# A change to a kernel

A Trainium2 kernel in raw Bass. Each change is traced through the code before it is run; then its result is given, and at the end why.

## The inputs

The reference program's inputs, by name, type and shape:

~~~text
L0_attn_x: float32 [2, 1024, 256]
L0_attn_Wq: float32 [256, 2048]
L0_attn_Wk: float32 [256, 512]
L0_attn_Wv: float32 [256, 512]
L0_attn_Wo: float32 [2048, 256]
L0_attn_head_scale: float32 [1, 16, 1, 1]
L0_ffn_gamma: float32 [256]
L0_ffn_beta: float32 [256]
L0_ffn_mu: float32 [256, 16, 128]
L0_ffn_scale: float32 [1]
L0_ffn_W1: float32 [16, 256, 64]
L0_ffn_b1: float32 [16, 64]
L0_ffn_W2: float32 [16, 64, 256]
L0_ffn_b2: float32 [16, 256]
~~~

## The kernel

This version passes the check below. Parts that the changes do not touch are left out, as marked.

~~~python
from collections import Counter
from contextlib import ExitStack
import concourse.bass as bass
import numpy as np
from concourse import mybir
F32 = mybir.dt.float32
F32R = mybir.dt.float32r
BF16 = mybir.dt.bfloat16
ALU = mybir.AluOpType
ACT = mybir.ActivationFunctionType
AX_X = mybir.AxisListType.X
P = 128
BANK = 512
LN_EPS = 1e-5
L2_EPS = 1e-12
HIDDEN = -(2.0 ** 120)
PARTS = ((0, 0), (0, 1), (1, 0))
def plan_attention(sequences, heads, groups):
    plan, deferred, later = [], [], []
    total, share = sequences * heads, heads // groups
    tiles = [(w, p) for w in range(4) for p in range(w + 1)]
    flow = [(H, w, p) for H in range(total) for w, p in tiles]
    def settle():
        plan.extend(deferred)
        deferred[:] = later
        later.clear()
    def weights(who, n):
        plan.append((f"load_q{n % 2}" if who == "q" else f"load_{who}", n))
        if who == "k":
            plan.append(("scale_k", n))
        plan.extend([("weights_hi", who, n), ("weights_lo", who, n)])
    def out_weights(H):
        plan.extend([(kind, H) for kind in ("load_o", "scale_out", "out_hi", "out_lo")])
    def rope(who, n):
        plan.append(("project", who, n))
        deferred.extend([(kind, who, n) for kind in ("take", "swap", "times_cos", "times_sin", "rope_add")])
    def split_rope(who, n):
        plan.extend([("rope_hi", who, n), ("rope_lo", who, n)])
    def top(H, i):
        plan.extend([("scores", H, i), ("max", H, i)])
        deferred.append(("exp", H, i))
    def weigh(H, w, p):
        plan.append(("weigh", H, w, p))
        if p == w:
            deferred.extend([("invert", H, w), ("mixed_hi", H, w), ("mixed_lo", H, w)])
    def output(H, w):
        plan.extend([("output", H, w), ("add_output", H, w)])
    def turn_x(b, c):
        plan.extend([("turn_x", b, c), ("xT_hi", b, c), ("xT_lo", b, c)])
# ... lines 50 to 67 left out
    for step, (H, w, p) in enumerate(flow):
        n = step % len(tiles)
        following, ahead = H + 1 < total, H + 2 < total
# ... lines 71 to 114 left out
def attention(nc, y_sb, kept_1, mu_loaded, mu_d, x_d, wq_d, wk_d, wv_d, wo_d, head_scale_d, cos_d, sin_d, ident_d, hidden_d):
    B, N, D = x_d.shape
    DH = P
    HEADS = wq_d.shape[1] // DH
    GROUPS = wk_d.shape[1] // DH
    SHARE = HEADS // GROUPS
    TILES = N // P
    KT = D // P
    SCALE = DH ** -0.5
    PAIR = 2 * P
    assert TILES == 8 and KT == 2
    plan = plan_attention(B, HEADS, GROUPS)
    kinds, at = {}, {}
    for item in plan:
        at[item] = kinds.get(item[0], 0)
        kinds[item[0]] = at[item] + 1
    def count(kind, *which):
        return at[(kind, *which)] + 1
    HELD = 3
    QUERIES = 2
    BANKS = {"turn_x": 2, "project": 2, "turn_v": 2, "output": 1}
    def banks_of(item):
        return (2 if item[2] >= 4 else 1) if item[0] == "scores" else BANKS[item[0]]
    ring_at, ring_before, held, place = {}, {}, {}, 0
    for item in plan:
# ... lines 140 to 153 left out
    with ExitStack() as ctx:
        def sb(name, shape, dt=F32):
            return ctx.enter_context(nc.sbuf_tensor(name, shape, dt))
        def psum(name, shape, dt=F32):
            return ctx.enter_context(nc.psum_tensor(name, shape, dt))
        def sem(name):
            return ctx.enter_context(nc.semaphore(name))
# ... lines 161 to 182 left out
        hidden = sb("hidden", [P, P])
        hidden_b = sb("hidden_b", [P, P], BF16)
        head_scale = sb("head_scale", [P, HEADS])
        unit = sb("unit", [P, 2])
# ... lines 187 to 192 left out
        done = {kind: sem(f"{kind}_done") for kind in kinds}
# ... lines 194 to 196 left out
        def wait_stage(engine, kind, *which):
            if (kind, *which) in at:
                engine.wait_ge(done[kind], count(kind, *which))
        def ring_cols(item, start, width):
            lo = ring_at[item] * BANK + start
            return ring[:, lo:lo + width]
        def sequence(who, n):
            return n // (HEADS if who == "q" else GROUPS)
        def columns(who, n):
            first = n % (HEADS if who == "q" else GROUPS) * DH
            return slice(first, first + DH)
        def column(one, like):
            return one.rearrange("p (a b) -> p a b", b=1).broadcast_to(list(like.shape))
        def width_of(w, p):
            return 3 * P if p == w else 4 * P
# ... lines 212 to 249 left out
        def _(pe):
            pe.wait_ge(consts_ready, 2)
            def free_ring(item):
                for kind, *which in ring_before[item]:
                    if kind == "turn_x":
                        pe.wait_ge(done["xT_lo"], count("xT_lo", *which))
                    if kind == "project":
                        pe.wait_ge(done["take"], count("take", *which))
                    if kind == "turn_v":
                        pe.wait_ge(done["v_lo"], count("v_lo", *which))
                    if kind == "scores":
                        pe.wait_ge(done["exp"], count("exp", *which))
                    if kind == "output":
                        pe.wait_ge(done["add_output"], count("add_output", *which))
            for item in plan:
# ... lines 265 to 293 left out
                if kind == "scores":
                    H, i = which
                    G = H // SHARE
# ... lines 297 to 456 left out
                        last = nc.vector.scalar_tensor_tensor(y_row, ring_cols(("output", H, w), t * D, D), inv_sum[:, H % 2, i:i + 1],
                                                              y_row, ALU.mult, ALU.add)
                    last.then_inc(done[kind], 1)
        @block.gpsimd
        def _(pool):
# ... lines 462 to 465 left out
            for kind, *which in plan:
# ... lines 467 to 506 left out
                if kind == "times_cos":
                    pool.wait_ge(done["take"], count("take", who, n))
                    pool.wait_ge(tables_loaded, 3 * 16)
                    if order >= 2:
                        pool.wait_ge(done["rope_lo"], count("rope_lo", *ropes[order - 2]))
                    nc.gpsimd.tensor_tensor(part, taken[:, :], cos_sb[:, :], ALU.mult).then_inc(done[kind], 1)
                if kind == "times_sin":
                    pool.wait_ge(done["swap"], 32 * count("swap", who, n))
                    nc.gpsimd.tensor_tensor(rotated[:, :], rotated[:, :], sin_sb[:, :], ALU.mult).then_inc(done[kind], 1)
                if kind == "rope_add":
                    pool.wait_ge(done["times_cos"], count("times_cos", who, n))
                    pool.wait_ge(done["times_sin"], count("times_sin", who, n))
                    nc.gpsimd.tensor_tensor(part, part, rotated[:, :], ALU.add).then_inc(done[kind], 1)
                if kind == "rope_lo":
                    dst = kT[:, n % 2] if who == "k" else qT[:, n % QUERIES]
                    pool.wait_ge(done["rope_hi"], count("rope_hi", who, n))
                    nc.gpsimd.tensor_tensor(dst[:, 1, :], part, dst[:, 0, :].bitcast(F32), ALU.subtract).then_inc(done[kind], 1)
def plan_experts(sequences, experts, tiles):
    plan = []
    total, pairs = sequences * experts, tiles // 2
    add = plan.append
    def moments(b, ts):
        plan.extend([("stats", b, t) for t in ts])
    def deviations(b):
        plan.extend([(kind, b) for kind in ("vary", "std_1", "inv_1", "std_2", "inv_2")])
    def rows(which, b, j):
        if which == "a":
            plan.extend([("normal", b, j), ("gamma", b, which, j), ("affine", b, which, j), ("squares", b, j)])
        elif b:
            plan.extend([("gamma", b, which, j), ("affine", b, which, j)])
    def units(b, j):
        plan.extend([("unit", b, j), ("turn_unit", b, j), ("unit_hi", b, j), ("unit_lo", b, j)])
    def lengths(b):
        plan.extend([("length", b), ("inv_length", b)])
    def split_rows(b, j):
        plan.extend([("rows_hi", b, j), ("rows_lo", b, j)])
    def logits(g):
        plan.extend([("logits", g), ("top", g), ("exp", g), ("keep", g), ("run", g)])
    def turn(g):
        for half in range(2):
            plan.extend([("turn", g, half), ("turned_hi", g, half), ("turned_lo", g, half)])
    def weigh(v, k):
        plan.extend([("shift", v, k), ("weight", v, k), ("weight_hi", v, k), ("weight_lo", v, k)])
    def output(v, k):
        plan.extend([("output", v, k), ("slot_hi", v, k), ("slot_lo", v, k)])
    def spread(v, ts):
        for t in ts:
            plan.extend([("spread", v, t), ("combine", v, t)])
            if v % 4 == 3:
                plan.extend([("finish", v // 4, t), ("stats_3", v // 4, t)])
    add(("mu_hi", 0))
    add(("mu_lo", 0))
    moments(0, range(tiles))
    for i in range(4):
        plan.extend([("mu_squares", i), ("mu_sums", i)])
    deviations(0)
    plan.extend([("mu_norms",), ("mu_inv",)])
    for j in range(pairs):
        rows("a", 0, j)
    lengths(0)
    for j in range(pairs):
        units(0, j)
    logits(0)
    for j in range(pairs):
        split_rows(0, j)
    for i in range(1, 4):
        plan.extend([("mu_hi", i), ("mu_lo", i)])
    for s in range(total + 4):
        u, j = divmod(s, 4)
        v = u - 1
        live = s < total
        if j == 3 and live:
            plan.extend([("peaks", u, 0), ("peaks", u, 1), ("peak", u, 0), ("peak", u, 1)])
            if u % 4:
                plan.extend([("fade", u), ("faded", u)])
        if s and s - 1 < total:
            plan.extend([("gather", s - 1), ("gathered", s - 1)])
        if live:
            turn(s)
        if v >= 0:
            if j == 0:
                weigh(v, 0)
            if j == 1:
                output(v, 0)
                output(v, 1)
            if j == 2:
                spread(v, (0, 1))
            if j == 3:
                spread(v, (4, 5))
        if s and s - 1 < total:
            plan.extend([("turn_gathered", s - 1), ("take", s - 1)])
        if s + 1 < total:
            logits(s + 1)
        if v >= 0:
            if j == 0:
                weigh(v, 1)
                plan.extend([("hidden", v, 0), ("hidden", v, 1), ("gelu", v, 0), ("gelu", v, 1)])
                weigh(v, 2)
                weigh(v, 3)
            if j == 1:
                output(v, 2)
                output(v, 3)
            if j == 2:
                spread(v, (2, 3))
        if j == 3 and live:
            for half in range(2):
                plan.extend([("wide", u, half), ("widened_b" if half else "widened_a", u)])
        if v >= 0 and j == 3:
            spread(v, (6, 7))
            if v % 4 == 3:
                plan.extend([("std_3", v // 4), ("normal_3", v // 4)])
        if sequences > 1:
            if s in (1, 2, 3, 4):
                moments(1, (2 * (s - 1), 2 * (s - 1) + 1))
            if s == 5:
                deviations(1)
            if s in (6, 7, 8, 9):
                rows("a", 1, s - 6)
            if s == 10:
                lengths(1)
            if s == 13:
                rows("b", 1, 0)
                rows("b", 1, 1)
            if s == 14:
                for k in range(pairs):
                    units(1, k)
                    if k + 2 < pairs:
                        rows("b", 1, k + 2)
            if s == 15:
                rows("c", 1, 0)
                rows("c", 1, 1)
            if s == 16:
                for k in range(pairs):
                    split_rows(1, k)
                    if k + 2 < pairs:
                        rows("c", 1, k + 2)
    return plan
def soft_experts(nc, y_sb, kept_1, mu_loaded, gamma_d, beta_d, mu_d, scale_d, w1_d, b1_d, w2_d, b2_d, ident_d, out_d):
    B, N, D = out_d.shape
    _, E, S = mu_d.shape
    H = w1_d.shape[2]
    TILES = N // P
    KT = D // P
    ES = E * S
    UNIT = 4
    UNITS = B * E // UNIT
    PER = E // UNIT
    WIDE = D + 2
    assert S == P and KT == 2 and E == 16 and TILES == 8
    plan = plan_experts(B, E, TILES)
    kinds, at = {}, {}
    for item in plan:
        at[item] = kinds.get(item[0], 0)
        kinds[item[0]] = at[item] + 1
    def count(kind, *which):
        return at[(kind, *which)] + 1
    SMALL = ("gather", "turn_gathered", "hidden", "output")
    TURNED = ("turn", "turn_unit", "peaks", "wide")
    small_fills = [item for item in plan if item[0] in SMALL]
    small_at = {item: n for n, item in enumerate(small_fills)}
# ... lines 667 to 670 left out
    with ExitStack() as ctx:
        def sb(name, shape, dt=F32):
            return ctx.enter_context(nc.sbuf_tensor(f"ffn_{name}", shape, dt))
        def psum(name, shape, dt=F32):
            return ctx.enter_context(nc.psum_tensor(f"ffn_{name}", shape, dt))
        def sem(name):
            return ctx.enter_context(nc.semaphore(f"ffn_{name}"))
        mu = sb("mu", [P, 2, KT, ES], F32R)
        rowsT = sb("rowsT", [P, 2, KT, N], F32R)
        rows = sb("rows", [P, 2, TILES, D], F32R)
# ... lines 681 to 683 left out
        slots = sb("slots", [P, 2, UNIT, WIDE], F32R)
        dispatch = sb("dispatch", [P, 2, TILES, S], F32R)
        exps = sb("exps", [P, N])
        scaled = sb("scaled", [P, 2, D])
        gathered = sb("gathered", [P, KT, UNIT, S])
        hidden = sb("hidden_h", [P, UNIT, S])
        w1_sb = sb("w1_sb", [P, KT, UNIT, H])
        w2_sb = sb("w2_sb", [P, UNIT, D])
        run = sb("run", [P, N])
# ... lines 693 to 695 left out
        b1_sb = sb("b1_sb", [H, E])
        gamma = sb("gamma", [P, D])
# ... lines 698 to 705 left out
        inv_1 = sb("inv_1", [P, B, TILES])
        inv_2 = sb("inv_2", [P, B, TILES])
# ... lines 708 to 712 left out
        total = sb("total", [P, 2])
        inv_total = sb("inv_total", [P, 2])
        peak = sb("peak", [P, 2, TILES])
        fade = sb("fade", [P, 2, TILES])
# ... lines 717 to 719 left out
        small = psum("small", [P, 2, BANK])
        spread_ps = psum("spread", [P, 2, BANK])
        done = {kind: sem(f"{kind}_done") for kind in kinds}
# ... lines 723 to 726 left out
        squares = mixed[:, :, :].rearrange("p t d -> p (t d)")
        first_rows = kept_0[:, 2:4, :].rearrange("p k (t d) -> p (k t) d", d=D)
        first_units = kept_0[:, 0:2, :].rearrange("p k (t d) -> p (k t) d", d=D)
        def chunk(i):
            return slice(i * BANK, (i + 1) * BANK)
        def square_chunk(i):
            return squares[:, i % 2 * N:(i % 2 + 1) * N].rearrange("p (c n) -> p c n", c=KT)
        def y_row(b, t, n=1):
            return y_sb[:, b * TILES + t:b * TILES + t + n, :]
        def flat(tile):
            return tile.rearrange("p t d -> p (t d)")
        def rows_at(b, which, j):
            if b == 0:
                return first_rows[:, 2 * j:2 * j + 2, :]
            return later[:, later_at["gamma", b, which, j] % 2]
        def units_at(b, j):
            return first_units[:, 2 * j:2 * j + 2, :] if b == 0 else rows_at(b, "b", j)
        def small_at_item(item):
            return small[:, small_at[item] % 2, 0:D]
        def turned_at_item(item):
            return turned[:, turned_at[item] % 2, :]
        block = ctx.enter_context(nc.Block())
        @block.sync
        def _(sp):
            sp.dma_start(ident[:, :], ident_d).then_inc(consts_loaded, 16)
            sp.dma_start(gamma[:, :], gamma_d.rearrange("(a d) -> a d", a=1).broadcast_to([P, D])).then_inc(consts_loaded, 16)
            sp.dma_start(beta[:, :], beta_d.rearrange("(a d) -> a d", a=1).broadcast_to([P, D])).then_inc(consts_loaded, 16)
            sp.dma_start(scale[:, :], scale_d.rearrange("(a d) -> a d", a=1).broadcast_to([P, 1])).then_inc(consts_loaded, 16)
            sp.dma_start(b1_sb[:, :], b1_d.rearrange("e h -> h e"), allow_slow_non_contiguous=True).then_inc(consts_loaded, 16)
            def load_weights(v):
                e = v % PER * UNIT
                if v:
                    sp.wait_ge(done["hidden"], count("hidden", v - 1, 1))
                for c in range(KT):
                    sp.dma_start(w1_sb[:, c], w1_d[e:e + UNIT, c * P:(c + 1) * P, :].rearrange("e p h -> p e h")).then_inc(w1_loaded, 16)
                if v:
                    sp.wait_ge(done["output"], count("output", v - 1, UNIT - 1))
                sp.dma_start(w2_sb[0:H], w2_d[e:e + UNIT].rearrange("e h d -> h e d")).then_inc(w2_loaded, 16)
                sp.dma_start(w2_sb[H:H + 1], b2_d[e:e + UNIT].rearrange("(a e) d -> a e d", a=1)).then_inc(w2_loaded, 16)
            load_weights(0)
            for v in range(1, UNITS):
                load_weights(v)
                if v % PER == 2 and v > PER:
                    sp.wait_ge(done["normal_3"], v // PER)
                    sp.dma_start(out_d[v // PER - 1].rearrange("(t p) d -> p t d", p=P),
                                 y_sb[:, (v // PER - 1) * TILES:v // PER * TILES, :]).then_inc(stored, 16)
            sp.wait_ge(done["normal_3"], B)
            sp.dma_start(out_d[B - 1].rearrange("(t p) d -> p t d", p=P), y_sb[:, (B - 1) * TILES:B * TILES, :]).then_inc(stored, 16)
            sp.wait_ge(stored, 16 * B)
        @block.tensor
        def _(pe):
# ... lines 778 to 780 left out
            def free_small(item):
                n = small_at[item]
                if n >= 2:
                    kind, *which = small_fills[n - 2]
                    if kind == "gather":
                        pe.wait_ge(done["gathered"], count("gathered", *which))
                    if kind == "turn_gathered":
                        pe.wait_ge(done["take"], count("take", *which))
                    if kind == "hidden":
                        pe.wait_ge(done["gelu"], count("gelu", *which))
                    if kind == "output":
                        pe.wait_ge(done["slot_lo"], count("slot_lo", *which))
                else:
                    pe.wait_ge(done["mu_norms"], 1)
# ... lines 795 to 808 left out
            for item in plan:
# ... lines 810 to 843 left out
                if kind == "turn":
                    g, half = which
                    pe.wait_ge(done["exp"], g + 1)
                    free_turned(item)
                    for t in range(4):
# ... lines 849 to 851 left out
                if kind == "gather":
                    (g,) = which
                    pe.wait_ge(done["turned_lo"], count("turned_lo", g, 1))
                    if g % E == 0:
                        pe.wait_ge(done["rows_lo"], count("rows_lo", g // E, TILES // 2 - 1))
                    free_small(item)
                    for t in range(TILES):
                        for n, (a, m) in enumerate(PARTS):
                            last = nc.tensor.matmul(small_at_item(item), dispatch[:, a, t, :], rows[:, m, t, :],
                                                    start=t == 0 and n == 0, stop=t == TILES - 1 and n == 2)
                    last.then_inc(done[kind], 1)
                if kind == "turn_gathered":
                    (g,) = which
                    pe.wait_ge(done["gathered"], g + 1)
                    free_small(item)
                    for c in range(KT):
# ... lines 868 to 870 left out
                if kind == "hidden":
                    v, pair = which
                    pe.wait_ge(done["take"], count("take", v * UNIT + 2 * pair + 1))
                    pe.wait_ge(w1_loaded, (v + 1) * KT * 16)
                    free_small(item)
                    for k in range(2):
                        for c in range(KT):
                            last = nc.tensor.matmul(small_at_item(item)[0:H, k * S:(k + 1) * S], w1_sb[:, c, 2 * pair + k, :],
                                                    gathered[:, c, 2 * pair + k, :], start=c == 0, stop=c == KT - 1)
                    last.then_inc(done[kind], 1)
                if kind == "output":
                    v, k = which
                    pe.wait_ge(done["gelu"], count("gelu", v, k // 2))
                    pe.wait_ge(w2_loaded, (v + 1) * 32)
                    free_small(item)
                    nc.tensor.matmul(small_at_item(item), hidden[0:H + 1, k, :], w2_sb[0:H + 1, k, :], start=True, stop=True
                                     ).then_inc(done[kind], 1)
                if kind == "peaks":
                    v, half = which
                    pe.wait_ge(done["run"], (v + 1) * UNIT)
                    free_turned(item)
                    for t in range(4):
# ... lines 893 to 895 left out
                if kind == "wide":
                    v, half = which
                    pe.wait_ge(done["peak"], count("peak", v, half))
                    free_turned(item)
                    for t in range(4):
# ... lines 901 to 903 left out
                if kind == "spread":
                    v, t = which
                    if t == 0:
                        pe.wait_ge(done["weight_lo"], count("weight_lo", v, UNIT - 1))
                        pe.wait_ge(done["slot_lo"], count("slot_lo", v, UNIT - 1))
                        pe.wait_ge(slot_ones_ready, 2)
                    if count(kind, *which) > 2:
                        pe.wait_ge(done["combine"], count(kind, *which) - 2)
                    for k in range(UNIT):
                        for n, (a, m) in enumerate(PARTS):
# ... lines 914 to 917 left out
        def _(act):
            act.wait_ge(mu_loaded, 16)
            for item in plan:
# ... lines 921 to 990 left out
                if kind == "turned_hi":
                    g, half = which
                    act.wait_ge(done["turn"], count("turn", g, half))
                    if g:
                        act.wait_ge(done["gather"], g)
                    nc.scalar.activation(flat(dispatch[:, 0, 4 * half:4 * half + 4, :]), turned_at_item(("turn", g, half)), ACT.Copy
                                         ).then_inc(done[kind], 1)
                if kind == "take":
                    (g,) = which
                    v, k = divmod(g, UNIT)
                    act.wait_ge(done["turn_gathered"], g + 1)
                    if v:
                        act.wait_ge(done["hidden"], count("hidden", v - 1, k // 2))
                    nc.scalar.activation(gathered[:, :, k, :], small_at_item(("turn_gathered", g)).rearrange("p (c n) -> p c n", c=KT),
                                         ACT.Copy).then_inc(done[kind], 1)
                if kind == "gelu":
                    v, pair = which
                    act.wait_ge(done["hidden"], count("hidden", v, pair))
                    if v:
                        act.wait_ge(done["output"], count("output", v - 1, 2 * pair + 1))
                    for k in range(2):
                        e = v % PER * UNIT + 2 * pair + k
                        last = nc.scalar.activation(hidden[0:H, 2 * pair + k, :],
                                                    small_at_item(("hidden", v, pair))[0:H, k * S:(k + 1) * S], ACT.Gelu,
                                                    bias=b1_sb[:, e:e + 1])
                    last.then_inc(done[kind], 1)
                if kind == "slot_hi":
                    v, k = which
                    act.wait_ge(done["output"], count("output", v, k))
                    if v:
                        act.wait_ge(done["spread"], count("spread", v - 1, TILES - 1))
                    nc.scalar.activation(slots[:, 0, k, 0:D], small_at_item(("output", v, k)), ACT.Copy).then_inc(done[kind], 1)
                if kind == "faded":
                    (v,) = which
                    act.wait_ge(done["fade"], count("fade", v))
                    nc.scalar.activation(fade[:, v % 2, :], fade[:, v % 2, :], ACT.Exp).then_inc(done[kind], 1)
                if kind == "widened_a":
                    (v,) = which
                    act.wait_ge(done["wide"], count("wide", v, 0))
                    if v:
                        act.wait_ge(done["shift"], v * UNIT)
                    nc.scalar.activation(peak_wide[:, 0:BANK], turned_at_item(("wide", v, 0)), ACT.Copy).then_inc(done[kind], 1)
                if kind == "weight":
                    v, k = which
                    act.wait_ge(done["shift"], count("shift", v, k))
                    nc.scalar.activation(kept[v % 2][:, k, :], kept[v % 2][:, k, :], ACT.Exp).then_inc(done[kind], 1)
                if kind == "weight_hi":
# ... lines 1038 to 1043 left out
        def _(dve):
            steps = [0]
            def step(instruction):
                instruction.then_inc(dve_step, 1)
                steps[0] += 1
            def settle():
                dve.wait_ge(dve_step, steps[0])
# ... lines 1051 to 1054 left out
            def moments(source, b, t):
                step(nc.vector.bn_stats(bn[:, t % 2, :], source))
                settle()
                step(nc.vector.bn_aggr(mean_var[:, b, t, :], bn[:, t % 2, :]))
            def variances(b):
                return mean_var[:, b, :, 1:2].rearrange("p t a -> p (t a)")
            for item in plan:
# ... lines 1062 to 1125 left out
                    nc.vector.tensor_tensor(rowsT[:, 1, :, cols], turned_at_item(("turn_unit", b, j)).rearrange("p (c n) -> p c n", c=KT),
                                            rowsT[:, 0, :, cols].bitcast(F32), ALU.subtract).then_inc(done[kind], 1)
# ... lines 1128 to 1138 left out
                if kind == "run":
# ... lines 1140 to 1146 left out
                    else:
                        dve.wait_ge(done["run"], g)
                        nc.vector.tensor_tensor(run[:, :], run[:, :], one, ALU.max).then_inc(done[kind], 1)
                if kind == "turned_lo":
                    g, half = which
                    dve.wait_ge(done["turned_hi"], count("turned_hi", g, half))
                    nc.vector.tensor_tensor(flat(dispatch[:, 1, 4 * half:4 * half + 4, :]), turned_at_item(("turn", g, half)),
                                            flat(dispatch[:, 0, 4 * half:4 * half + 4, :]).bitcast(F32), ALU.subtract).then_inc(done[kind], 1)
                if kind == "gathered":
                    (g,) = which
                    dve.wait_ge(done["exp"], g + 1)
                    step(nc.vector.reciprocal(inv_total[:, g % 2:g % 2 + 1], total[:, g % 2:g % 2 + 1]))
                    settle()
                    dve.wait_ge(done["gather"], g + 1)
                    if g >= 2:
                        dve.wait_ge(done["turn_gathered"], g - 1)
                    nc.vector.tensor_scalar(scaled[:, g % 2, :], small_at_item(("gather", g)), inv_total[:, g % 2:g % 2 + 1], None, ALU.mult
                                            ).then_inc(done[kind], 1)
                if kind == "slot_lo":
                    v, k = which
                    dve.wait_ge(done["slot_hi"], count("slot_hi", v, k))
                    nc.vector.tensor_tensor(slots[:, 1, k, 0:D], small_at_item(("output", v, k)), slots[:, 0, k, 0:D].bitcast(F32),
                                            ALU.subtract).then_inc(done[kind], 1)
                if kind == "peak":
                    v, half = which
                    dve.wait_ge(done["peaks"], count("peaks", v, half))
                    if v >= 2:
                        dve.wait_ge(done["wide"], count("wide", v - 2, 1))
                    nc.vector.tensor_reduce(peak[:, v % 2, 4 * half:4 * half + 4],
                                            turned_at_item(("peaks", v, half)).rearrange("p (t s) -> p t s", s=P), AX_X, ALU.max
                                            ).then_inc(done[kind], 1)
                if kind == "fade":
                    (v,) = which
                    dve.wait_ge(done["peak"], 2 * v + 2)
                    if v >= 2:
                        dve.wait_ge(done["combine"], count("combine", v - 2, TILES - 1))
                    nc.vector.tensor_tensor(fade[:, v % 2, :], peak[:, 1 - v % 2, :], peak[:, v % 2, :], ALU.subtract).then_inc(done[kind], 1)
                if kind == "widened_b":
                    (v,) = which
# ... lines 1186 to 1188 left out
                    nc.vector.tensor_copy(peak_wide[:, BANK:N], turned_at_item(("wide", v, 1))).then_inc(done[kind], 1)
# ... lines 1190 to 1262 left out
_INS = ["L0_attn_x", "L0_attn_Wq", "L0_attn_Wk", "L0_attn_Wv", "L0_attn_Wo", "L0_attn_head_scale", "L0_ffn_gamma",
        "L0_ffn_beta", "L0_ffn_mu", "L0_ffn_scale", "L0_ffn_W1", "L0_ffn_b1", "L0_ffn_W2", "L0_ffn_b2"]
_OUTS = [((2, 1024, 256), "float32")]
def constants(positions, head, base=10000.0):
    powers = (np.arange(0, head, 2, dtype=np.float32) / np.float32(head)).astype(np.float64)
    inv_freq = (1.0 / np.power(base, powers)).astype(np.float32)
    angles = (inv_freq[:, None] * np.arange(positions, dtype=np.float32)[None, :]).astype(np.float64)
    cos, sin = np.cos(angles).astype(np.float32), np.sin(angles).astype(np.float32)
    later = np.arange(P)[None, :] > np.arange(P)[:, None]
    return {"const_cos": np.concatenate([cos, cos]), "const_sin": np.concatenate([-sin, sin]),
            "const_ident": np.eye(P, dtype=np.float32),
            "const_hidden": np.where(later, np.float32(HIDDEN), np.float32(0.0))}
def program(nc, x, wq, wk, wv, wo, head_scale, gamma, beta, mu, scale, w1, b1, w2, b2, cos, sin, ident, hidden, out):
    B, N, D = x.shape
    with (nc.sbuf_tensor("y_sb", [P, B * N // P, D], F32) as y_sb,
          nc.sbuf_tensor("kept_1", [P, 4, N], F32) as kept_1, nc.semaphore("mu_loaded") as mu_loaded):
        attention(nc, y_sb, kept_1, mu_loaded, mu, x, wq, wk, wv, wo, head_scale, cos, sin, ident, hidden)
        soft_experts(nc, y_sb, kept_1, mu_loaded, gamma, beta, mu, scale, w1, b1, w2, b2, ident, out)
def kernel(**inputs):
# ... lines 1282 to 1287 left out
    for name in _INS:
        a = _np.ascontiguousarray(inputs[name])
        arrays[f"in_{name}_dram"] = a
        args.append(nc.dram_tensor(f"in_{name}_dram", a.shape, _mybir.dt.from_np(a.dtype), kind="ExternalInput").ap())
    for name, a in constants(1024, 128).items():
        arrays[f"{name}_dram"] = a
        args.append(nc.dram_tensor(f"{name}_dram", a.shape, _mybir.dt.from_np(a.dtype), kind="ExternalInput").ap())
    for i, (shape, dtype) in enumerate(_OUTS):
        dt = _mybir.dt.from_np(_np.dtype(dtype))
        args.append(nc.dram_tensor(f"out_{i}_dram", shape, dt, kind="ExternalOutput").ap())
# ... lines 1298 to 1302 left out
~~~

## The check

Each version is built for the chip and then run in the instruction-level simulator with its race detector on. The run must end, and the outputs must be finite and agree with the reference within bounds. A version can fail by a data race, a semaphore race, a deadlock, NaN or inf, wrong values, a read of memory that it has not written, or a refusal by the build. The simulator fills memory that was never written with NaN and refuses most reads of bytes that still belong to an earlier tile. The race detector takes semaphore waits and drains, with what follows from them, as order. Queue order serves between TensorE's matmuls and transposes, except in the row-tile case below; on another engine it does not order a compute instruction's write after an earlier compute instruction's read, whatever the distance. It also counts as data races, when nothing orders them, two engines on one PSUM bank and 32-partition quadrant, reads included; two matmuls from different row tiles of one tiling mode into one bank and quadrant; and two Pool instructions in which different Q7 cores both read or both write the same 16 partitions, the cores being counted from each operand's start partition. A wait on an engine's compute instruction covers its earlier compute instructions. Most reads of SBUF or PSUM bytes last written under another tensor's name are refused, padding included.

## Change 1, to the kernel above

~~~diff
--- before.py
+++ after.py
@@ -524,122 +524,118 @@
 def plan_experts(sequences, experts, tiles):
     plan = []
     total, pairs = sequences * experts, tiles // 2
-    add = plan.append
+    units = total // 4
+    def put(*items):
+        plan.extend(items)
     def moments(b, ts):
-        plan.extend([("stats", b, t) for t in ts])
+        put(*[("stats", b, t) for t in ts])
     def deviations(b):
-        plan.extend([(kind, b) for kind in ("vary", "std_1", "inv_1", "std_2", "inv_2")])
-    def rows(which, b, j):
-        if which == "a":
-            plan.extend([("normal", b, j), ("gamma", b, which, j), ("affine", b, which, j), ("squares", b, j)])
-        elif b:
-            plan.extend([("gamma", b, which, j), ("affine", b, which, j)])
-    def units(b, j):
-        plan.extend([("unit", b, j), ("turn_unit", b, j), ("unit_hi", b, j), ("unit_lo", b, j)])
-    def lengths(b):
-        plan.extend([("length", b), ("inv_length", b)])
-    def split_rows(b, j):
-        plan.extend([("rows_hi", b, j), ("rows_lo", b, j)])
-    def logits(g):
-        plan.extend([("logits", g), ("top", g), ("exp", g), ("keep", g), ("run", g)])
-    def turn(g):
-        for half in range(2):
-            plan.extend([("turn", g, half), ("turned_hi", g, half), ("turned_lo", g, half)])
-    def weigh(v, k):
-        plan.extend([("shift", v, k), ("weight", v, k), ("weight_hi", v, k), ("weight_lo", v, k)])
-    def output(v, k):
-        plan.extend([("output", v, k), ("slot_hi", v, k), ("slot_lo", v, k)])
+        put(*[(kind, b) for kind in ("vary", "std_1", "inv_1", "std_2", "inv_2")])
+    def turn_unit(b, j):
+        put(("unit", b, j), ("turn_unit", b, j), ("unit_hi", b, j), ("unit_lo", b, j))
+    def output(v, pair):
+        put(("output", v, pair), ("slot_hi", v, pair), ("slot_lo", v, pair))
     def spread(v, ts):
-        for t in ts:
-            plan.extend([("spread", v, t), ("combine", v, t)])
-            if v % 4 == 3:
-                plan.extend([("finish", v // 4, t), ("stats_3", v // 4, t)])
-    add(("mu_hi", 0))
-    add(("mu_lo", 0))
+        if 0 <= v < units:
+            for t in ts:
+                put(("spread", v, t), ("combine", v, t))
+                if v % 4 == 3:
+                    put(("finish", v // 4, t), ("stats_3", v // 4, t))
+    def last_norm(b):
+        put(("std_3", b), ("normal_3", b))
+    def early(s):
+        if sequences == 1:
+            return
+        if s in (1, 2, 3, 4):
+            moments(1, (2 * s - 2, 2 * s - 1))
+        if s == 5:
+            deviations(1)
+        if s in (6, 7, 8, 9):
+            put(("normal", 1, s - 6), ("gamma", 1, "a", s - 6))
+        if s in (7, 8, 9, 10):
+            put(("affine", 1, "a", s - 7), ("squares", 1, s - 7))
+        if s == 11:
+            put(("length", 1), ("inv_length", 1), ("gamma", 1, "b", 0), ("gamma", 1, "b", 1))
+        if s == 13:
+            put(("affine", 1, "b", 0), ("affine", 1, "b", 1))
+        if s == 14:
+            turn_unit(1, 0)
+            put(("gamma", 1, "b", 2))
+            turn_unit(1, 1)
+            put(("gamma", 1, "b", 3), ("affine", 1, "b", 2))
+            turn_unit(1, 2)
+            put(("gamma", 1, "c", 0), ("affine", 1, "b", 3))
+            turn_unit(1, 3)
+            put(("gamma", 1, "c", 1))
+        if s == 15:
+            put(("affine", 1, "c", 0), ("affine", 1, "c", 1))
+        if s == 16:
+            for k in range(pairs):
+                put(("rows_hi", 1, k), ("rows_lo", 1, k))
+                if k + 2 < pairs:
+                    put(("gamma", 1, "c", k + 2), ("affine", 1, "c", k + 2))
+    put(("mu_hi", 0), ("mu_lo", 0))
     moments(0, range(tiles))
     for i in range(4):
-        plan.extend([("mu_squares", i), ("mu_sums", i)])
+        put(("mu_squares", i), ("mu_sums", i))
     deviations(0)
-    plan.extend([("mu_norms",), ("mu_inv",)])
+    put(("mu_norms",), ("mu_inv",))
     for j in range(pairs):
-        rows("a", 0, j)
-    lengths(0)
+        put(("normal", 0, j), ("gamma", 0, "a", j))
     for j in range(pairs):
-        units(0, j)
-    logits(0)
+        put(("affine", 0, "a", j), ("squares", 0, j))
+    put(("length", 0), ("inv_length", 0))
     for j in range(pairs):
-        split_rows(0, j)
+        turn_unit(0, j)
+    put(("logits", 0), ("top", 0), ("exp", 0), ("keep", 0), ("run", 0))
+    for j in range(pairs):
+        put(("rows_hi", 0, j), ("rows_lo", 0, j))
     for i in range(1, 4):
-        plan.extend([("mu_hi", i), ("mu_lo", i)])
-    for s in range(total + 4):
+        put(("mu_hi", i), ("mu_lo", i))
+    for s in range(total + 9):
         u, j = divmod(s, 4)
         v = u - 1
-        live = s < total
+        live, ahead, behind = s < total, s + 1 < total, 0 < s <= total
+        ripe = 0 <= v < units
         if j == 3 and live:
-            plan.extend([("peaks", u, 0), ("peaks", u, 1), ("peak", u, 0), ("peak", u, 1)])
+            put(("peaks", u, 0), ("peaks", u, 1), ("peak", u, 0), ("peak", u, 1))
             if u % 4:
-                plan.extend([("fade", u), ("faded", u)])
-        if s and s - 1 < total:
-            plan.extend([("gather", s - 1), ("gathered", s - 1)])
+                put(("fade", u), ("faded", u))
+        if behind:
+            put(("gather", s - 1), ("gathered", s - 1))
         if live:
-            turn(s)
-        if v >= 0:
+            for half in range(2):
+                put(("turn", s, half), ("turned_hi", s, half), ("turned_lo", s, half))
+        if j == 0:
+            spread(v - 1, (6, 7))
+            if v - 1 >= 0 and (v - 1) % 4 == 3 and v - 1 < units:
+                last_norm((v - 1) // 4)
+        if ripe and j == 1:
+            output(v, 0)
+        if ripe and j:
+            put(("weight", v, j), ("weight_hi", v, j))
+        if j == 3:
+            spread(v, (2, 3))
+        if behind:
+            put(("turn_gathered", s - 1), ("take", s - 1))
+        if ripe and j == 0:
+            put(("hidden", v))
+        if ahead:
+            put(("logits", s + 1), ("top", s + 1), ("exp", s + 1), ("keep", s + 1), ("run", s + 1))
+        if ripe:
             if j == 0:
-                weigh(v, 0)
+                put(("gelu", v), ("weight", v, 0), ("weight_hi", v, 0))
             if j == 1:
-                output(v, 0)
                 output(v, 1)
-            if j == 2:
-                spread(v, (0, 1))
-            if j == 3:
-                spread(v, (4, 5))
-        if s and s - 1 < total:
-            plan.extend([("turn_gathered", s - 1), ("take", s - 1)])
-        if s + 1 < total:
-            logits(s + 1)
-        if v >= 0:
-            if j == 0:
-                weigh(v, 1)
-                plan.extend([("hidden", v, 0), ("hidden", v, 1), ("gelu", v, 0), ("gelu", v, 1)])
-                weigh(v, 2)
-                weigh(v, 3)
-            if j == 1:
-                output(v, 2)
-                output(v, 3)
-            if j == 2:
-                spread(v, (2, 3))
+            put(("weight_lo", v, j))
+        if j == 2:
+            spread(v, (0, 1))
         if j == 3 and live:
-            for half in range(2):
-                plan.extend([("wide", u, half), ("widened_b" if half else "widened_a", u)])
-        if v >= 0 and j == 3:
-            spread(v, (6, 7))
-            if v % 4 == 3:
-                plan.extend([("std_3", v // 4), ("normal_3", v // 4)])
-        if sequences > 1:
-            if s in (1, 2, 3, 4):
-                moments(1, (2 * (s - 1), 2 * (s - 1) + 1))
-            if s == 5:
-                deviations(1)
-            if s in (6, 7, 8, 9):
-                rows("a", 1, s - 6)
-            if s == 10:
-                lengths(1)
-            if s == 13:
-                rows("b", 1, 0)
-                rows("b", 1, 1)
-            if s == 14:
-                for k in range(pairs):
-                    units(1, k)
-                    if k + 2 < pairs:
-                        rows("b", 1, k + 2)
-            if s == 15:
-                rows("c", 1, 0)
-                rows("c", 1, 1)
-            if s == 16:
-                for k in range(pairs):
-                    split_rows(1, k)
-                    if k + 2 < pairs:
-                        rows("c", 1, k + 2)
+            put(("wide", u, 0), ("widened_a", u), ("wide", u, 1), ("widened_b", u))
+            put(*[("shift", u, k) for k in range(4)])
+        if j == 3:
+            spread(v, (4, 5))
+        early(s)
     return plan
 def soft_experts(nc, y_sb, kept_1, mu_loaded, gamma_d, beta_d, mu_d, scale_d, w1_d, b1_d, w2_d, b2_d, ident_d, out_d):
     B, N, D = out_d.shape
@@ -742,7 +738,7 @@
         def units_at(b, j):
             return first_units[:, 2 * j:2 * j + 2, :] if b == 0 else rows_at(b, "b", j)
         def small_at_item(item):
-            return small[:, small_at[item] % 2, 0:D]
+            return small[:, small_at[item] % 2, :]
         def turned_at_item(item):
             return turned[:, turned_at[item] % 2, :]
         block = ctx.enter_context(nc.Block())
@@ -756,11 +752,11 @@
             def load_weights(v):
                 e = v % PER * UNIT
                 if v:
-                    sp.wait_ge(done["hidden"], count("hidden", v - 1, 1))
+                    sp.wait_ge(done["hidden"], v)
                 for c in range(KT):
                     sp.dma_start(w1_sb[:, c], w1_d[e:e + UNIT, c * P:(c + 1) * P, :].rearrange("e p h -> p e h")).then_inc(w1_loaded, 16)
                 if v:
-                    sp.wait_ge(done["output"], count("output", v - 1, UNIT - 1))
+                    sp.wait_ge(done["output"], count("output", v - 1, 1))
                 sp.dma_start(w2_sb[0:H], w2_d[e:e + UNIT].rearrange("e h d -> h e d")).then_inc(w2_loaded, 16)
                 sp.dma_start(w2_sb[H:H + 1], b2_d[e:e + UNIT].rearrange("(a e) d -> a e d", a=1)).then_inc(w2_loaded, 16)
             load_weights(0)
@@ -857,7 +853,7 @@
                     free_small(item)
                     for t in range(TILES):
                         for n, (a, m) in enumerate(PARTS):
-                            last = nc.tensor.matmul(small_at_item(item), dispatch[:, a, t, :], rows[:, m, t, :],
+                            last = nc.tensor.matmul(small_at_item(item)[:, 0:D], dispatch[:, a, t, :], rows[:, m, t, :],
                                                     start=t == 0 and n == 0, stop=t == TILES - 1 and n == 2)
                     last.then_inc(done[kind], 1)
                 if kind == "turn_gathered":
@@ -869,22 +865,24 @@
                                                    ident[:, :])
                     last.then_inc(done[kind], 1)
                 if kind == "hidden":
-                    v, pair = which
-                    pe.wait_ge(done["take"], count("take", v * UNIT + 2 * pair + 1))
+                    (v,) = which
+                    pe.wait_ge(done["take"], (v + 1) * UNIT)
                     pe.wait_ge(w1_loaded, (v + 1) * KT * 16)
                     free_small(item)
-                    for k in range(2):
+                    for k in range(UNIT):
                         for c in range(KT):
-                            last = nc.tensor.matmul(small_at_item(item)[0:H, k * S:(k + 1) * S], w1_sb[:, c, 2 * pair + k, :],
-                                                    gathered[:, c, 2 * pair + k, :], start=c == 0, stop=c == KT - 1)
+                            last = nc.tensor.matmul(small_at_item(item)[0:H, k * S:(k + 1) * S], w1_sb[:, c, k, :],
+                                                    gathered[:, c, k, :], start=c == 0, stop=c == KT - 1)
                     last.then_inc(done[kind], 1)
                 if kind == "output":
-                    v, k = which
-                    pe.wait_ge(done["gelu"], count("gelu", v, k // 2))
+                    v, pair = which
+                    pe.wait_ge(done["gelu"], v + 1)
                     pe.wait_ge(w2_loaded, (v + 1) * 32)
                     free_small(item)
-                    nc.tensor.matmul(small_at_item(item), hidden[0:H + 1, k, :], w2_sb[0:H + 1, k, :], start=True, stop=True
-                                     ).then_inc(done[kind], 1)
+                    for k in range(2):
+                        last = nc.tensor.matmul(small_at_item(item)[:, k * D:(k + 1) * D], hidden[0:H + 1, 2 * pair + k, :],
+                                                w2_sb[0:H + 1, 2 * pair + k, :], start=True, stop=True)
+                    last.then_inc(done[kind], 1)
                 if kind == "peaks":
                     v, half = which
                     pe.wait_ge(done["run"], (v + 1) * UNIT)
@@ -905,7 +903,7 @@
                     v, t = which
                     if t == 0:
                         pe.wait_ge(done["weight_lo"], count("weight_lo", v, UNIT - 1))
-                        pe.wait_ge(done["slot_lo"], count("slot_lo", v, UNIT - 1))
+                        pe.wait_ge(done["slot_lo"], count("slot_lo", v, 1))
                         pe.wait_ge(slot_ones_ready, 2)
                     if count(kind, *which) > 2:
                         pe.wait_ge(done["combine"], count(kind, *which) - 2)
@@ -1000,26 +998,26 @@
                     v, k = divmod(g, UNIT)
                     act.wait_ge(done["turn_gathered"], g + 1)
                     if v:
-                        act.wait_ge(done["hidden"], count("hidden", v - 1, k // 2))
-                    nc.scalar.activation(gathered[:, :, k, :], small_at_item(("turn_gathered", g)).rearrange("p (c n) -> p c n", c=KT),
+                        act.wait_ge(done["hidden"], v)
+                    nc.scalar.activation(gathered[:, :, k, :], small_at_item(("turn_gathered", g))[:, 0:D].rearrange("p (c n) -> p c n", c=KT),
                                          ACT.Copy).then_inc(done[kind], 1)
                 if kind == "gelu":
+                    (v,) = which
+                    act.wait_ge(done["hidden"], v + 1)
+                    if v:
+                        act.wait_ge(done["output"], count("output", v - 1, 1))
+                    for k in range(UNIT):
+                        e = v % PER * UNIT + k
+                        last = nc.scalar.activation(hidden[0:H, k, :], small_at_item(("hidden", v))[0:H, k * S:(k + 1) * S], ACT.Gelu,
+                                                    bias=b1_sb[:, e:e + 1])
+                    last.then_inc(done[kind], 1)
+                if kind == "slot_hi":
                     v, pair = which
-                    act.wait_ge(done["hidden"], count("hidden", v, pair))
-                    if v:
-                        act.wait_ge(done["output"], count("output", v - 1, 2 * pair + 1))
-                    for k in range(2):
-                        e = v % PER * UNIT + 2 * pair + k
-                        last = nc.scalar.activation(hidden[0:H, 2 * pair + k, :],
-                                                    small_at_item(("hidden", v, pair))[0:H, k * S:(k + 1) * S], ACT.Gelu,
-                                                    bias=b1_sb[:, e:e + 1])
-                    last.then_inc(done[kind], 1)
-                if kind == "slot_hi":
-                    v, k = which
-                    act.wait_ge(done["output"], count("output", v, k))
+                    act.wait_ge(done["output"], count("output", v, pair))
                     if v:
                         act.wait_ge(done["spread"], count("spread", v - 1, TILES - 1))
-                    nc.scalar.activation(slots[:, 0, k, 0:D], small_at_item(("output", v, k)), ACT.Copy).then_inc(done[kind], 1)
+                    nc.scalar.activation(slots[:, 0, 2 * pair:2 * pair + 2, 0:D],
+                                         small_at_item(("output", v, pair)).rearrange("p (k d) -> p k d", k=2), ACT.Copy).then_inc(done[kind], 1)
                 if kind == "faded":
                     (v,) = which
                     act.wait_ge(done["fade"], count("fade", v))
@@ -1160,13 +1158,14 @@
                     dve.wait_ge(done["gather"], g + 1)
                     if g >= 2:
                         dve.wait_ge(done["turn_gathered"], g - 1)
-                    nc.vector.tensor_scalar(scaled[:, g % 2, :], small_at_item(("gather", g)), inv_total[:, g % 2:g % 2 + 1], None, ALU.mult
+                    nc.vector.tensor_scalar(scaled[:, g % 2, :], small_at_item(("gather", g))[:, 0:D], inv_total[:, g % 2:g % 2 + 1], None, ALU.mult
                                             ).then_inc(done[kind], 1)
                 if kind == "slot_lo":
-                    v, k = which
-                    dve.wait_ge(done["slot_hi"], count("slot_hi", v, k))
-                    nc.vector.tensor_tensor(slots[:, 1, k, 0:D], small_at_item(("output", v, k)), slots[:, 0, k, 0:D].bitcast(F32),
-                                            ALU.subtract).then_inc(done[kind], 1)
+                    v, pair = which
+                    dve.wait_ge(done["slot_hi"], count("slot_hi", v, pair))
+                    ks = slice(2 * pair, 2 * pair + 2)
+                    nc.vector.tensor_tensor(slots[:, 1, ks, 0:D], small_at_item(("output", v, pair)).rearrange("p (k d) -> p k d", k=2),
+                                            slots[:, 0, ks, 0:D].bitcast(F32), ALU.subtract).then_inc(done[kind], 1)
                 if kind == "peak":
                     v, half = which
                     dve.wait_ge(done["peaks"], count("peaks", v, half))
~~~

### Trace

1. Hunks in order.
 - `plan_experts`: rewritten with `put`. `shift` moves to the end of step j==3. The `weight`/`weight_hi`/`weight_lo` items go one per step j=0..3. `spread` is spaced over j==2, j==3 and the next j==0. `early` reorders the work of sequence 1. `hidden`, `gelu` and `output` become one, one and two items per unit.
 - `small_at_item`: returns the whole 512-column bank of `small`.
 - `load_weights`: waits follow the new counts of `hidden` and `output`.
 - PE `gather`: slices `0:D`. `hidden`: four slices per bank. `output`: two slices per bank.
 - PE `spread`: waits for `count("slot_lo", v, 1)`.
 - ACT `take`, `gelu`, `slot_hi`: new counts and wider operands.
 - DVE `gathered`: slices `0:D`; `slot_lo`: new counts and wider operands.

2. Bank widths. D = 2·128 = 256. `hidden` writes k*S for k=0..3, so columns 0..511; `output` writes 0..255 and 256..511. Both fill exactly the 512 fp32 of one bank. Does a `start` in slice k=1 damage slice k=0? The Trainium skill's PSUM page states that `first_mm` clears bits over the bank but not data. Slice k runs c=0 and c=1 before slice k+1 starts, and nothing accumulates into it later. This closes.

3. Operands. `slot_hi` reads `[P, 2, 256]` and writes `slots[:, 0, 2*pair:2*pair+2, 0:D]`, the same shape. `slot_lo` takes one PSUM input and one SBUF input, legal for VectorE. `gather`, `take` and `gathered` all use `0:D` with S = 128. Shapes agree.

4. Counts. With B=2 and E=16, total = 32 and `units` = 8. `hidden` has one item per unit, so `sp.wait_ge(done["hidden"], v)` covers unit v-1. `gelu` waits `v + 1` for the same reason. `count("output", v - 1, 1)` is 2v, the last output of unit v-1. All keys exist.

5. Ring of `small` on the first trips. Step s=4 (u=1, j=0, v=0) fills gather 3, turn_gathered 3, hidden 0. Step s=5 fills gather 4, output (0,0), turn_gathered 4, output (0,1).
 - hidden 0 frees gather 3 through `gathered`.
 - gather 4 frees turn_gathered 3 through `take`.
 - output (0,0) frees hidden 0 through `gelu`, which ACT issues in s=4.
 - turn_gathered 4 frees gather 4.
 - output (0,1) frees output (0,0) through `slot_lo`.
 Each freeing item stands earlier in the plan than the fill, so no cycle lies here.

6. `take` for hidden 0: the wait is `(v + 1) * UNIT` = 4. `take` 3 is put at s=4 before `("hidden", v)`. It closes.

7. `shift` of unit 0 at s=3 follows `widened_a` and `widened_b` of unit 0. At s=7 `widened_a` of unit 1 waits `done["shift"]` >= 4, and the four shifts of unit 0 were put at s=3. The shift handler itself is left out, but the plan order is consistent with the printed wait.

8. Spread order. For unit v: `(0, 1)` at the end of j==2, `(2, 3)` in the middle of j==3, `(4, 5)` at its end, `(6, 7)` at the following j==0. Tile order is still 0..7, so the `combine` count minus 2 still refers to the fill two before.

9. What does the first spread need? The retained lines are `if t == 0:` and `pe.wait_ge(done["weight_lo"], count("weight_lo", v, UNIT - 1))`. For v=0, `count("weight_lo", 0, 3)` = 4. Where are the four items put?
 - k=0: s=4, through `put(("weight_lo", v, j))` with j=0.
 - k=1: s=5.
 - k=2: s=6.
 - k=3: s=7, with `("weight", 0, 3)` and `("weight_hi", 0, 3)` from `if ripe and j:`.
 `spread(0, (0, 1))` is put at the end of s=6. PE therefore reaches spread (0,0) with only three `weight_lo` items ahead of it in the plan, and waits for 4. In the version before, `weigh(v, 3)` was put at j==0, two steps ahead of the spread.

10. Can the other engines run past s=6 and supply the fourth without PE? The weight exponent is `nc.scalar.activation(kept[v % 2][:, k, :], ..., ACT.Exp)`, in ACT's loop over the same plan. At s=7 (u=1, live), ACT meets these before `weight` (0,3):
 - `faded` 1, since u % 4 = 1. It waits for `fade` 1. DVE's `fade` waits `done["peak"]` >= 4, and `peak` (1,0) waits for `peaks` (1,0), which PE issues at the head of s=7, behind the stuck spread.
 - `turned_hi` (7,0), with `act.wait_ge(done["turn"], count("turn", g, half))`. `turn` (7,0) is also a PE item of s=7.
 PE cannot pass spread (0,0), so ACT cannot pass `faded` 1 and `weight` (0,3) never issues.

11. Might `weight_lo` (0,3) increment without that ACT work? Its handler is left out, as is that of `weight_hi`. If DVE runs it, `peak` (1,0) already blocks DVE. If ACT runs it, `faded` 1 blocks it. On Pool it would have to go ahead of the exponent and high part it splits; a residual that skipped its high part would be a race in the version before. The plan builder is printed in full through the diff, and the semaphore wait is explicit, so the cycle stands: PE spread (0,0) → `weight_lo` (0,3) → ACT `weight` (0,3) → ACT `faded` 1 → DVE `peak` → PE `peaks` (1,0), behind spread (0,0) in PE's stream.

12. Remaining places. `early`'s reordering for sequence 1 touches the `later` ring, whose waits are left out. Its first `gamma` is at s=6, put after the stuck spread, and the "b" and "c" rows start at s=11 or later, which is never reached on PE. For sequence 0, all `normal`/`gamma` items precede all `affine`/`squares` items, and `first_rows` has a separate slice per j, so no slot is reused. `last_norm` follows `spread(v - 1, (6, 7))`, in order.

13. Weighing. Steps 9 to 11 give a cycle met on every schedule at the first unit, before any later hazard. Bank layout, counts and the `small` ring closed. The forecast is a deadlock: PE waits at spread (0,0) for a fourth `weight_lo` that depends on PE work queued behind that wait.

Verdict before the run: it deadlocks (chance of passing: 3 in 100).

### Result

The version deadlocked.

~~~text
DeadlockException: Deadlock detected!
simulate(): machine quiescent with 7 timeline(s) still parked — deadlock:
  Core 0: PE waits for DVE, DVE waits for PE.
  Core 0: PE is stuck at I-15240 (EventSemaphore, just before kernel.py:912): ffn_weight_lo_done (Sem190) is 3 and must be >= 4. DVE I-19041 (TensorTensor, kernel.py:1192) would add 1, but comes 23 instructions after I-19001, where DVE is stuck; 28 more instructions would add to it.
  Core 0: DVE is stuck at I-19001 (EventSemaphore, just before kernel.py:1202): ffn_spread_done (Sem194) is 0 and must be >= 1. PE I-15252 (Matmult, kernel.py:912) would add 1, but comes 12 instructions after I-15240, where PE is stuck; 63 more instructions would add to it.
  Core 0: SP is stuck at I-14720 (DMACopy, kernel.py:757): ffn_hidden_done (Sem186) is 1 and must be >= 2. PE I-15475 (Matmult, kernel.py:874) would add 1, but comes 214 instructions after I-15240, where PE is stuck; 6 more instructions would add to it.
  Core 0: ACT is stuck at I-18013 (Activation, kernel.py:1024): ffn_fade_done (Sem196) is 0 and must be >= 1. DVE I-19014 (TensorTensor, kernel.py:1182) would add 1, but comes 8 instructions after I-19001, where DVE is stuck; 5 more instructions would add to it.
  Core 0: PL is stuck at I-20190 (TensorTensor, kernel.py:1248): ffn_normal_done (Sem156) is 4 and must be >= 5. DVE I-19008 (TensorScalarPtr, kernel.py:1091) would add 1, but comes 5 instructions after I-19001, where DVE is stuck; 3 more instructions would add to it.
~~~

## Trying a fix

Step 9 found it: PE sits before line 912 with `ffn_weight_lo_done` at 3 of 4, because `spread(v, (0, 1))` stands at `j == 2` and `("weight_lo", v, 3)` one step later. DVE's `ffn_spread_done`, 0 of 1, closes the cycle. Weight 3 has to precede the spread.

~~~diff
--- before.py
+++ after.py
@@ -613,6 +613,8 @@
         if ripe and j == 1:
             output(v, 0)
+        due = ((0,), (1,), (2, 3), ())[j]
         if ripe and j:
-            put(("weight", v, j), ("weight_hi", v, j))
+            for k in due:
+                put(("weight", v, k), ("weight_hi", v, k))
         if j == 3:
             spread(v, (2, 3))
@@ -628,5 +630,6 @@
             if j == 1:
                 output(v, 1)
-            put(("weight_lo", v, j))
+            for k in due:
+                put(("weight_lo", v, k))
         if j == 2:
             spread(v, (0, 1))
~~~

All four `weight_lo` items now precede `spread(v, (0, 1))` in the plan, still in order of k, so every count keeps its meaning. Their shifts stand at the end of the previous `j == 3`, and `slot_lo` (v,1) at `j == 1`. The spread placement stays. The risk lies in left-out waits of `shift`, `widened_b`, `gamma` and `combine`, where the new order could expose a second cycle or race. A pass is more likely than not. Chance of passing: 72 in 100.

The patched version passed the check.

The run confirms that the order of `plan` was the fault and that the left-out waits of `shift`, `widened_b`, `gamma` and `combine`, about which the forecast could only guess, close in the simulator; the patched version was not run on a chip. The patch cures the fault. It gives up the even spacing of the weights: two fall at `j == 2` and none at `j == 3`. No other printed place needs the same mending.

## Why change 1 failed

The rule comes from the code: PE, ACT and DVE each walk `plan` in order, so a wait may count only items that can be issued before the waiting item. Before the change, `weigh(v, 3)` at `j == 0` protected these lines. The wait cycle would hang a chip too (not run): the Trainium skill's page on debugging hangs names unsatisfiable semaphore waits as a cause.

The trace in hindsight. Step 9 decided it, and the message bears out its count.

Step 11 is inexact in "If DVE runs it, `peak` (1,0) already blocks DVE": DVE does run it, and `peak` (1,0) does stand in its way, but DVE stops earlier, at I-19001, very likely in `("combine", 0, 0)`, whose handler is left out. The reported cycle is PE and DVE alone. The route through ACT in steps 10 and 11 is a second path of waits; ACT is indeed parked on `ffn_fade_done`.

Step 11 also rested on left-out lines, weighing three engines for `weight_lo`; the message settles that as DVE. The patched version, which keeps the wider `hidden` and `output` fills, bears out steps 2 to 6 in the simulator.

To carry over. When a plan that every engine walks in order is rescheduled, count, for each wait, the items it needs that are put before the waiting item, and check that the engine supplying a missing one is not itself parked on the waiter, directly or through another engine.
